# A change to a kernel

A Trainium2 kernel in raw Bass. Each change is traced through the code before it is run; then its result is given, and at the end why.

## The inputs

From the reference program:

~~~python
kernel_name = 'mk_metaformer_d1_conv_nhwc128_r2_3d5edc'
_drawn_inputs = setup_inputs
def setup_inputs(seed: int=0):
    np.random.seed(seed)
    _w = jnp.asarray
    def _rec_inputs():
        import jax
        import jax.numpy as jnp
        _gk = jax.random.key(seed)
        x = -0.0003972 + 0.9999 * jax.random.normal(jax.random.fold_in(_gk, 1), (1, 160, 160, 64), jnp.float32)
        return x
    x = _rec_inputs()
    def _L0_conv_setup():
        import jax, jax.numpy as jnp
        import numpy as np
        B, N, D, H, DH = (1, 160, 64, 4, 32)
        INNER = H * DH
        key = jax.random.key(seed)
        ks = jax.random.split(key, 7)
        sd = D ** (-0.5)
        return {'pairwise_repr': jax.random.normal(ks[0], (B, N, N, D), dtype=jnp.float32), 'mask': jnp.ones((B, N), dtype=bool), 'Wq': jax.random.normal(ks[1], (D, INNER), dtype=jnp.float32) * sd, 'Wk': jax.random.normal(ks[2], (D, INNER), dtype=jnp.float32) * sd, 'Wv': jax.random.normal(ks[3], (D, INNER), dtype=jnp.float32) * sd, 'Wg': jax.random.normal(ks[4], (D, INNER), dtype=jnp.float32) * sd, 'Wo': jax.random.normal(ks[5], (INNER, D), dtype=jnp.float32) * INNER ** (-0.5), 'Wb': jax.random.normal(ks[6], (D, H), dtype=jnp.float32) * sd}
    _L0_conv_all = _L0_conv_setup()
    _L0_conv_in = {k: v for k, v in _L0_conv_all.items() if k in ('mask', 'Wq', 'Wk', 'Wv', 'Wg', 'Wo', 'Wb')}
    del _L0_conv_all
    def _L0_ffn_setup():
        import jax, jax.numpy as jnp
        import numpy as np
        B, N, D, C, E, K = (8, 4096, 64, 64, 8, 2)
        key = jax.random.key(seed)
        k0, k1, k2 = jax.random.split(key, 3)
        x = jax.random.normal(k0, (B, N, D), dtype=jnp.float32)
        router_w = jax.random.normal(k1, (D, E), dtype=jnp.float32) * 0.05
        router_b = jnp.zeros((E,), dtype=jnp.float32)
        expert_w = jax.random.normal(k2, (E, D, C), dtype=jnp.float32) * (1.0 / np.sqrt(D))
        expert_b = jnp.zeros((E, C), dtype=jnp.float32)
        return {'x': x, 'router_w': router_w, 'router_b': router_b, 'expert_w': expert_w, 'expert_b': expert_b}
    _L0_ffn_all = _L0_ffn_setup()
    _L0_ffn_in = {k: v for k, v in _L0_ffn_all.items() if k in ('router_w', 'router_b', 'expert_w', 'expert_b')}
    del _L0_ffn_all
    return {'x': x, 'L0_conv_mask': _L0_conv_in['mask'], 'L0_conv_Wq': _L0_conv_in['Wq'], 'L0_conv_Wk': _L0_conv_in['Wk'], 'L0_conv_Wv': _L0_conv_in['Wv'], 'L0_conv_Wg': _L0_conv_in['Wg'], 'L0_conv_Wo': _L0_conv_in['Wo'], 'L0_conv_Wb': _L0_conv_in['Wb'], 'L0_ffn_router_w': _L0_ffn_in['router_w'], 'L0_ffn_router_b': _L0_ffn_in['router_b'], 'L0_ffn_expert_w': _L0_ffn_in['expert_w'], 'L0_ffn_expert_b': _L0_ffn_in['expert_b']}
def setup_inputs(seed=0):
    import zlib
    import numpy as np
    out = dict(_drawn_inputs(seed))
    spreads = {'L0_ffn_router_b': (0.0, 0.1), 'L0_ffn_expert_b': (0.0, 0.1)}
    factors = {}
    for name, (base, spread) in spreads.items():
        noise = np.random.default_rng([zlib.crc32(name.encode()), seed]).standard_normal(out[name].shape)
        drawn = base * np.exp(spread * noise) if base else spread * noise
        out[name] = jnp.asarray(drawn.astype(out[name].dtype))
    for name, factor in factors.items():
        out[name] = (out[name] * factor).astype(out[name].dtype)
    return out
~~~

## The kernel

This version passes the check below. Parts that the changes do not touch are left out, as marked.

~~~python
from contextlib import ExitStack
import concourse.bass as bass
from concourse import mybir
ALU = mybir.AluOpType
ACT = mybir.ActivationFunctionType
AX = mybir.AxisListType
F32 = mybir.dt.float32
F16 = mybir.dt.float16
P = 128
N = 160
D = 64
H = 4
DH = 32
E = 8
RG = 4
# ... lines 16 to 21 stand in the diff
UP = 16.0
SCALE = DH ** -0.5
EPS1, EPS2 = 1e-6, 1e-5
FAR = 1e30
ROOT_D = float(D) ** 0.5
def need(eng, sem, value):
    if isinstance(value, int) and value <= 0:
        return
    eng.wait_ge(sem, value)
def build(nc, x, WqT, WkT, Wv, Wg, Wo, Wb, router_w, router_b, expert_w, expert_b, mask, out):
    with ExitStack() as ctx:
        def sb(name, shape, dt=F32):
            return ctx.enter_context(nc.sbuf_tensor(name, shape, dt))
        def sem(name):
            return ctx.enter_context(nc.semaphore(name))
        ps_scores = [[ctx.enter_context(nc.psum_tensor(f"ps_scores{a}{b}", [P, 512], F32))
                      for b in range(2)] for a in range(2)]
        ps_y = ctx.enter_context(nc.psum_tensor("ps_y", [P, 512], F32))
        ps_pt = ctx.enter_context(nc.psum_tensor("ps_pt", [P, 512], F32))
# ... lines 41 to 58 stand in the diff
        eb_raw = sb("eb_raw", [P, T, D])
        eb_hi = sb("eb_hi", [P, T, D], F16)
        eb_diff = sb("eb_diff", [P, T, D])
        eb_sel = sb("eb_sel", [P, T, D], F16)
        is_lo = sb("is_lo", [P, 2])
        bias32 = sb("bias32", [P, NT, N])
# ... lines 65 to 83 stand in the diff
        v_main = [sb(f"v_main{a}", [P, RG, P]) for a in range(2)]
        v_bd = [sb(f"v_bd{a}", [P, RG, H, DH]) for a in range(2)]
        gate = [sb(f"gate{a}", [P, TG]) for a in range(2)]
# ... lines 87 to 98 left out
        x1 = [sb(f"x1_{a}", [P, T, D]) for a in range(2)]
# ... lines 100 to 108 left out
        add2 = [sb(f"add2{a}", [P, 2, D]) for a in range(2)]
        ymix = sb("ymix", [P, T, D])
# ... lines 111 to 125 stand in the diff
        rinv_done, pnm_done, pnr_done, tr_done = sem("rinv_done"), sem("pnm_done"), sem("pnr_done"), sem("tr_done")
        alpha_done, beta_done, ptm_done, ptb_done = sem("alpha_done"), sem("beta_done"), sem("ptm_done"), sem("ptb_done")
        v_done, v_evac, vr_done, vr_evac = sem("v_done"), sem("v_evac"), sem("vr_done"), sem("vr_evac")
        g_done, g_evac = sem("g_done"), sem("g_evac")
        av_done, og_done, ogh_done, ogl_done = sem("av_done"), sem("og_done"), sem("ogh_done"), sem("ogl_done")
        wo_done, x1_done = sem("wo_done"), sem("x1_done")
        ln2A, ln2P, ln2S, hi2_ready, lo2_ready = sem("ln2A"), sem("ln2P"), sem("ln2S"), sem("hi2_ready"), sem("lo2_ready")
        t2_done, xs2_done = sem("t2_done"), sem("xs2_done")
        rt_done, lg_done, rt_step, rt_exp = sem("rt_done"), sem("lg_done"), sem("rt_step"), sem("rt_exp")
# ... lines 135 to 137 left out
        res_stored = [sem(f"res_stored{a}") for a in range(2)]
        x_flat = x.rearrange("a r j d -> (a r j d)")
        out_flat = out.rearrange("a r j d -> (a r j d)")
        b_flat = b_dram.rearrange("r h j -> (r h j)")
        tokens = lambda flat, start: flat[bass.ds(start, TG * D)].rearrange("(p t d) -> p t d", p=P, t=T)
        KE = ctx.enter_context(nc.Block())
        def pairs_loop(eng, body, first, end):
            with eng.Fori(0, (end - first) // 2) as i:
                body(i * 2 + first, first % 2)
# ... lines 147 to 157 stand in the diff
            step(2, 0, (1, 1, 1, 0, 1))
            pairs_loop(eng, lambda n, a: step(n, a, (1, 1, 1, 1, 1)), 3, GROUPS - 1)
            step(GROUPS - 1, 1, (1, 1, 1, 1, 0))
            step(GROUPS, 0, (0, 1, 1, 1, 0))
            step(GROUPS + 1, 1, (0, 0, 1, 1, 0))
# ... lines 163 to 171 stand in the diff
                ld(w_raw[rows, V0:V0 + 128], Wv)
# ... lines 173 to 235 stand in the diff
                load_res(g, a)
                store(g - 4, a)
# ... lines 238 to 246 left out
        def _(pool):
# ... lines 248 to 252 left out
            pool.memset(eps2[:], D * EPS2).then_inc(const_ready, 1)
            pool.memset(c_stack[:], 0.0).then_inc(const_ready, 1)
            pool.memset(is_lo[:], 0.0).then_inc(const_ready, 1)
            for e in range(E):
                pool.memset(order[:, :, e], float(E - e)).then_inc(const_ready, 1)
            pool.wait_ge(const_ready, 16)
            pool.affine_select(out=ident[:], in_=ident[:], compare_op=ALU.not_equal, fill=1.0, base=0,
                               pattern=[[-1, P]], channel_multiplier=1).then_inc(const_ready, 1)
            pool.affine_select(out=is_lo[:, 0:1], in_=is_lo[:, 0:1], compare_op=ALU.is_gt, fill=1.0, base=80,
# ... lines 262 to 278 stand in the diff
                pool.wait_ge(rinv_done, 4 * g + r + 1)
                need(pool, beta_done, 4 * g + r - 1)
                pool.tensor_tensor(pn_main[a][:], probs[a][:, 0:H, 0:P],
                                   rinv[a][:, 0:H].unsqueeze(2).broadcast_to([P, H, P]), ALU.mult).then_inc(pnm_done, 1)
            def og_low(g, r):
                pool.wait_ge(ogh_done, 4 * g + r + 1)
                pool.tensor_tensor(og_lo[:, N * r:N * r + N], og[:, N * r:N * r + N], og_hi[:, N * r:N * r + N],
                                   ALU.subtract).then_inc(ogl_done, 1)
            def mix(g, t):
# ... lines 288 to 291 left out
                pool.tensor_tensor(add2[a][:], add1[a][:, 0:2, :], add1[a][:, 2:4, :], ALU.add).then_inc(mix_step, 1)
# ... lines 293 to 295 left out
                pool.tensor_tensor(ymix[:, t, :], add2[a][:, 0, :], add2[a][:, 1, :], ALU.add).then_inc(mix_step, 1)
            def step(n, a, do):
                att, wo, ex, fin, _ = do
                for r in range(RG):
# ... lines 300 to 306 stand in the diff
                    if r == 2 and fin: mix(n - 3, 3)
                    if r == 2 and fin: mix(n - 3, 4)
# ... lines 309 to 332 stand in the diff
                act.wait_ge(max_done, 8 * n + 2 * r + u + 1)
                need(act, pnm_done, 4 * n + r - 1)
                need(act, pnr_done, 2 * (4 * n + r - 1))
# ... lines 336 to 364 left out
            def tanh_gate(n, a, c):
                act.wait_ge(g_done, 2 * n + c + 1)
                need(act, og_done, 4 * (n - 1))
                act.activation(gate[a][:, CH * c:CH * c + CH], ps_m[:, 0:CH], ACT.Tanh,
                               scale=0.5 / UP).then_inc(g_evac, 1)
# ... lines 370 to 373 left out
            def router_exp(g):
                act.wait_ge(rt_step, 21 * g + 12)
                act.activation(rs[:, 5, :], rs[:, 4, :], ACT.Exp, scale=1.0 / UP).then_inc(rt_exp, 1)
            def keep_coef(g):
                act.wait_ge(ct_done, g + 1)
                act.activation(c_t[:], ps_m16[:, 0:P], ACT.Copy).then_inc(ct_evac, 1)
            def step(n, a, do):
                att, wo, ex, fin, more = do
                for r in range(RG):
                    g1, r1, on1 = back(n, r, 1, do)
                    g2, r2, on2 = back(n, r, 2, do)
# ... lines 385 to 391 stand in the diff
                    if r == 2 and more: y_high(n + 1, 0, 1)
                    if att: exp(n, r, 0)
                    if r == 2 and ex: keep_xs2(n - 2)
                    if on2: pt_alpha(g2, r2)
                    if r == 0 and att: y_high(n, 1, 1)
# ... lines 397 to 403 stand in the diff
                    if on3: og_high(g3, r3)
                    if r == 0 and att: tanh_gate(n, a, 1)
                    if r == 3 and ex: router_exp(n - 2)
# ... lines 407 to 410 left out
        def _(dve):
            made = [0]
            def prep(ins):
# ... lines 414 to 479 stand in the diff
                dve.wait_ge(s_done, i + 1)
                dve.tensor_reduce(negmax[a][:, k0:k1],
                                  ps_scores[a][u][:, 0:(k1 - k0) * N].rearrange("i (k j) -> i k j", j=N),
                                  AX.X, ALU.max, negate=True).then_inc(max_done, 1)
# ... lines 484 to 504 left out
            def gated(n, r, a):
# ... lines 506 to 509 left out
                dve.scalar_tensor_tensor(out=og[:, N * r:N * r + N], in0=gate[a][:, N * r:N * r + N], scalar=1.0,
                                         in1=ps_o[:, 0:N], op0=ALU.add, op1=ALU.mult).then_inc(og_done, 1)
            def keep_v_rest(n, a):
                dve.wait_ge(vr_done, n + 1)
                need(dve, av_done, 4 * (n - 1))
                dve.tensor_tensor(v_bd[a][:],
                                  ps_m[:, 0:RG * DH].rearrange("j (r e) -> j r e", r=RG).unsqueeze(2).broadcast_to([P, RG, H, DH]),
                                  headmask[:].unsqueeze(1).unsqueeze(3).broadcast_to([P, RG, H, DH]),
# ... lines 518 to 529 stand in the diff
                flat = coef[:].rearrange("p t e -> p (t e)")
                for k in steps:
                    if k == 0:
                        dve.wait_ge(rt_done, g + 1)
                        tt(L, ps_m[:, 0:T * E].rearrange("p (t e) -> p t e", t=T), rb[:], ALU.add).then_inc(lg_done, 1)
# ... lines 535 to 573 left out
            def finish(g, a):
# ... lines 575 to 579 left out
                dve.scalar_tensor_tensor(out=res[a][:], in0=yall[:], scalar=1.0 / UP, in1=x1[a][:],
                                         op0=ALU.mult, op1=ALU.add).then_inc(res_done, 1)
            def step(n, a, do):
                att, wo, ex, fin, more = do
                b = 1 - a
                for r in range(RG):
                    g1, r1, on1 = back(n, r, 1, do)
                    g2, r2, on2 = back(n, r, 2, do)
                    g3, r3, on3 = back(n, r, 3, do)
                    if att: row_max(n, r, 0)
# ... lines 590 to 596 stand in the diff
                    if r == 2 and more: y_low(n + 1, 0, 1)
                    if r == 3 and ex: route(n - 2, range(4, 7))
                    if att: row_max(n, r, 1)
                    if r == 0 and att: keep_v_rest(n, a)
                    if r == 1 and fin: weigh(n - 3, 2)
                    if r == 3 and ex: route(n - 2, range(7, 9))
                    if r == 3 and wo: attention_out(n - 1, b)
                    if r == 3 and ex: route(n - 2, range(9, 13))
# ... lines 605 to 611 stand in the diff
                    if r == 1 and more: y_low(n + 1, 0, 0)
                    if r == 2 and more: y_low(n + 1, 0, 3)
                    if r == 1 and fin: weigh(n - 3, 4)
                    if r == 2 and ex: route(n - 2, range(0, 1))
                    if r == 3 and ex: route(n - 2, range(13, 22))
                    if r == 3 and ex: weigh(n - 2, 0)
            for h in range(H):
                y_low(0, 0, h)
            run_steps(dve, step)
# ... lines 621 to 652 stand in the diff
                    pe.wait_ge(xs_loaded[a], 16 * g + 32 - 16 * a)
                need(pe, ylo_done, i)
                cols = xs[a][:, CH * c:CH * c + CH]
                mm(ps_y[:, 0:CH], lhsT=g_hi[:, h, :], rhs=cols, start=True, stop=False)
                mm(ps_y[:, 0:CH], lhsT=g_lo[:, h, :], rhs=cols, start=False, stop=True).then_inc(y_done, 1)
            def scores(n, r, u, a):
# ... lines 659 to 661 left out
                full, part = xs[a][:, N * r:N * r + N], xs_mask[a][:, N * r:N * r + N]
# ... lines 663 to 711 left out
            def project_v(n, a):
                take_m(v_evac, n + 1)
                for r in range(RG):
                    cols = xs[a][:, N * r:N * r + P]
                    mm(ps_m[:, P * r:P * r + P], lhsT=cols, rhs=w_hi[:, V0:V0 + P], start=True, stop=False)
                    last = mm(ps_m[:, P * r:P * r + P], lhsT=cols, rhs=w_lo[:, V0:V0 + P], start=False, stop=True)
                last.then_inc(v_done, 1)
            def project_v_rest(n, a):
                take_m(vr_evac, n + 1)
                for r in range(RG):
                    cols = xs[a][:, N * r + P:N * r + N]
                    for h in range(H):
                        o = ps_m[32 * h:32 * h + 32, DH * r:DH * r + DH]
                        mm(o, lhsT=cols, rhs=w_hi[:, V0 + DH * h:V0 + DH * h + DH], start=True, stop=False)
                        last = mm(o, lhsT=cols, rhs=w_lo[:, V0 + DH * h:V0 + DH * h + DH], start=False, stop=True)
                last.then_inc(vr_done, 1)
            def project_gate(n, a, c):
                take_m(g_evac, 2 * n + c + 1)
                cols = xs[a][:, CH * c:CH * c + CH]
                mm(ps_m[:, 0:CH], lhsT=w_hi[:, G0:G0 + P], rhs=cols, start=True, stop=False)
# ... lines 732 to 738 stand in the diff
                for t in range(T):
                    mm(ps_m[:, E * t:E * t + E], lhsT=xs2[:, t, :], rhs=w_hi[:, R0:R0 + E], start=True, stop=False)
                    last = mm(ps_m[:, E * t:E * t + E], lhsT=xs2[:, t, :], rhs=w_lo[:, R0:R0 + E], start=False, stop=True)
                last.then_inc(rt_done, 1)
            def project_out(g):
                take_m(x1_done, g + 1)
                pe.wait_ge(ogl_done, 4 * g + 4)
                for t in range(T):
# ... lines 747 to 749 left out
                    last = mm(o, lhsT=og_lo[:, t:TG:T], rhs=w_hi[:, O0:O0 + D], start=False, stop=True)
# ... lines 751 to 765 left out
            def step(n, a, do):
                att, wo, ex, fin, more = do
                b = 1 - a
                if not isinstance(n, int) or n >= 3: reader[:] = prod_done, 5 * (n - 3) + 1
                elif n == 2: reader[:] = x1_done, n - 1
                elif n == 1: reader[:] = g_evac, 2 * n
                for r in range(RG):
                    g2, r2, on2 = back(n, r, 2, do)
                    g3, r3, on3 = back(n, r, 3, do)
                    if att: scores(n, r, 0, a)
                    if r == 0 and att: project_v(n, a)
                    if r == 1 and fin: experts(n - 3, 1)
                    if r == 2 and fin: turn_coef(n - 3)
                    if r == 0 and att: y_of(n, 1, 0, a)
                    if r == 1 and att: y_of(n, 1, 3, a)
                    if r == 2 and more: y_of(n + 1, 0, 1, b)
                    if att: scores(n, r, 1, a)
                    if r == 0 and att: project_v_rest(n, a)
                    if r == 1 and fin: experts(n - 3, 2)
                    if r == 2 and ex: turn2(n - 2, a)
                    if r == 3 and wo: project_out(n - 1)
                    if on2: alpha(g2, r2)
                    if r == 0 and att: y_of(n, 1, 1, a)
                    if r == 2 and more: y_of(n + 1, 0, 2, b)
                    if on2: beta(g2, r2)
                    if r == 0 and att: project_gate(n, a, 0)
                    if r == 1 and fin: experts(n - 3, 3)
                    if r == 2 and fin: expert_bias(n - 3)
                    if on3: attend(g3, r3, a if r == 3 else b, on2)
                    if r == 0 and att: y_of(n, 1, 2, a)
                    if r == 1 and more: y_of(n + 1, 0, 0, b)
                    if r == 2 and more: y_of(n + 1, 0, 3, b)
                    if r == 0 and att: project_gate(n, a, 1)
                    if r == 1 and fin: experts(n - 3, 4)
                    if r == 2 and ex: router(n - 2)
                    if r == 3 and ex: experts(n - 2, 0)
# ... lines 802 to 825 left out
~~~

## The check

Each version is built for the chip and then run in the instruction-level simulator with its race detector on. The run must end, and the outputs must be finite and agree with the reference within bounds. A version can fail by a data race, a semaphore race, a deadlock, NaN or inf, wrong values, a read of memory that it has not written, or a refusal by the build. The simulator fills memory that was never written with NaN and refuses most reads of bytes that still belong to an earlier tile.

## Change 1, to the kernel above

~~~diff
--- before.py
+++ after.py
@@ -16,6 +16,8 @@
 TG = RG * N
 T = TG // P
 GROUPS = N // RG
+PAIRS = GROUPS // 2
+T2 = 2 * T
 REST = N - P
 CH = TG // 2
 NT = H + 1
@@ -41,18 +43,18 @@
         ps_o = ctx.enter_context(nc.psum_tensor("ps_o", [P, 512], F32))
         ps_m = ctx.enter_context(nc.psum_tensor("ps_m", [P, 512], F32))
         ps_m16 = ps_m[:].bitcast(F16)
+        turned16 = [[ps_m16, ps_pt[:].bitcast(F16)], [ps_scores[0][k][:].bitcast(F16) for k in range(2)]]
+        ps_bias = [ps_y, ps_o]
         ident = sb("ident", [P, P])
         ident16 = sb("ident16", [P, P], F16)
         headmask = sb("headmask", [P, H])
-        half = sb("half", [P, T])
-        eps1, eps2 = sb("eps1", [P, T]), sb("eps2", [P, T])
+        half = sb("half", [P, T2])
+        eps1, eps2 = sb("eps1", [P, T2]), sb("eps2", [P, T2])
         order = sb("order", [P, T, E])
         w_raw = sb("w_raw", [P, 844])
-        w_up = sb("w_up", [P, 844])
         w_hi = sb("w_hi", [P, 844], F16)
         w_lo = sb("w_lo", [P, 844], F16)
         qk_raw = sb("qk_raw", [P, 2, P])
-        g_up = sb("g_up", [P, H, P])
         g_hi = sb("g_hi", [P, H, P], F16)
         g_lo = sb("g_lo", [P, H, P], F16)
         rb = sb("rb", [P, T, E])
@@ -65,19 +67,20 @@
         bias_hi = sb("bias_hi", [P, NT, N], F16)
         bias_lo = sb("bias_lo", [P, NT, N], F16)
         V0, G0, X0, R0, B0, O0 = 0, 128, 256, 768, 776, 780
-        xin = [sb(f"xin{a}", [P, T, D]) for a in range(2)]
-        ln_s = [sb(f"ln_s{a}", [P, 4, T]) for a in range(2)]
-        xc = [sb(f"xc{a}", [P, T, D]) for a in range(2)]
-        sq = [sb(f"sq{a}", [P, T, D]) for a in range(2)]
-        xn = [sb(f"xn{a}", [P, T, D]) for a in range(2)]
-        hl = [sb(f"hl{a}", [P, T, 2, D], F16) for a in range(2)]
-        ln_v = [sb(f"ln_v{a}", [P, T]) for a in range(2)]
+        xin = [sb(f"xin{a}", [P, T2, D]) for a in range(2)]
+        ln_s = [sb(f"ln_s{a}", [P, 4, T2]) for a in range(2)]
+        xc = [sb(f"xc{a}", [P, T2, D]) for a in range(2)]
+        sq = [sb(f"sq{a}", [P, T2, D]) for a in range(2)]
+        xn = [sb(f"xn{a}", [P, T2, D]) for a in range(2)]
+        hl = [sb(f"hl{a}", [P, T2, 2, D], F16) for a in range(2)]
+        ln_v = [sb(f"ln_v{a}", [P, T2]) for a in range(2)]
+        xs_pair = [sb(f"xs_pair{a}", [P, 2 * TG], F16) for a in range(2)]
         xs_all = sb("xs_all", [P, GROUPS * TG], F16)
         wb = sb("wb", [P, 2, 32], F16)
         mask_u8 = sb("mask_u8", [P, N], mybir.dt.uint8)
         pen = sb("pen", [P, N])
         xs_mask = [sb(f"xs_mask{a}", [P, TG], F16) for a in range(2)]
-        b_stage = [sb(f"b_stage{a}", [P, N]) for a in range(2)]
+        b_stage = [sb(f"b_stage{a}", [P, 2, N]) for a in range(2)]
         xs = [sb(f"xs{a}", [P, TG], F16) for a in range(2)]
         y_hi = [sb(f"y_hi{c}", [P, H, CH], F16) for c in range(2)]
         y_lo = [sb(f"y_lo{c}", [P, H, CH], F16) for c in range(2)]
@@ -111,15 +114,15 @@
         yall = sb("yall", [P, T, D])
         res = [sb(f"res{a}", [P, T, D]) for a in range(2)]
         b_dram = nc.dram_tensor("bias_scratch", [N, 32, N], F32, kind="Internal").ap()
-        w_loaded, const_ready = sem("w_loaded"), sem("const_ready")
-        wprep, gprod_done, w_ready = sem("wprep"), sem("gprod_done"), sem("w_ready")
+        wb_loaded, w_loaded, const_ready = sem("wb_loaded"), sem("w_loaded"), sem("const_ready")
+        wprep, wb_ready, gprod_done, w_ready = sem("wprep"), sem("wb_ready"), sem("gprod_done"), sem("w_ready")
         x_loaded = [sem(f"x_loaded{a}") for a in range(2)]
         sq_done, sq2_done = sem("sq_done"), sem("sq2_done")
         lnA, lnP, lnS, hi_ready, lo_ready = sem("lnA"), sem("lnP"), sem("lnS"), sem("hi_ready"), sem("lo_ready")
         t1_done, xs_made, b_done, b_evac = sem("t1_done"), sem("xs_made"), sem("b_done"), sem("b_evac")
         xs_kept = [sem(f"xs_kept{a}") for a in range(2)]
         b_written = [sem(f"b_written{a}") for a in range(2)]
-        b_loaded, b_ready = sem("b_loaded"), sem("b_ready")
+        b_loaded, b_ready = [sem(f"b_loaded{k}") for k in range(2)], sem("b_ready")
         xs_loaded = [sem(f"xs_loaded{a}") for a in range(2)]
         y_done, yhi_done, ylo_done = sem("y_done"), sem("yhi_done"), sem("ylo_done")
         s_done, max_done, exp_done = sem("s_done"), sem("max_done"), sem("exp_done")
@@ -147,11 +150,11 @@
                 body(i * 2 + (first + 1), 1 - first % 2)
         N_CONST = 16 + 1 + 2
         def run_phase1(eng, step):
-            step(0, 0, 1, 0, 0)
-            step(1, 1, 1, 1, 0)
-            pairs_loop(eng, lambda n, a: step(n, a, 1, 1, 1), 2, GROUPS)
-            step(GROUPS, 0, 0, 1, 1)
-            step(GROUPS + 1, 1, 0, 0, 1)
+            for n in range(5):
+                step(n, n % 2, (1, n >= 1, n >= 2, n >= 3))
+            pairs_loop(eng, lambda n, a: step(n, a, (1, 1, 1, 1)), 5, PAIRS - 1)
+            for n in range(PAIRS - 1, PAIRS + 3):
+                step(n, n % 2, (n < PAIRS, n - 1 < PAIRS, n - 2 < PAIRS, n - 3 < PAIRS))
         def run_steps(eng, step):
             step(0, 0, (1, 0, 0, 0, 1))
             step(1, 1, (1, 1, 0, 0, 1))
@@ -163,9 +166,27 @@
             step(GROUPS + 2, 0, (0, 0, 0, 1, 0))
         def back(n, r, k, do):
             return (n, r - k, do[0]) if r >= k else (n - 1, r - k + RG, do[1])
-        N_WLOAD = 2 * 5 + 3 + T + 3 * T + 1
+        N_WLOAD = 2 * 4 + 3 + T + 3 * T + 1
         @KE.sync
         def _(sp):
+            def at(g, size):
+                return g * size if isinstance(g, int) else sp.snap(g * size)
+            def load_x(m, a):
+                start = at(m, 2 * TG * D)
+                need(sp, lnA, 3 * m - 3)
+                sp.dma_start(xin[a][:], x_flat[bass.ds(start, 2 * TG * D)].rearrange("(p t d) -> p t d", p=P, t=T2)).then_inc(x_loaded[a], 16)
+            def keep_xs(m, a):
+                start = at(m, 2 * TG)
+                sp.wait_ge(xs_made, m + 1)
+                sp.dma_start(xs_all[:, bass.ds(start, 2 * TG)], xs_pair[a][:]).then_inc(xs_kept[a], 16)
+            def store_bias(m, a):
+                start = at(m, 2 * P * N)
+                sp.wait_ge(b_evac, m + 1)
+                sp.dma_start(b_flat[bass.ds(start, 2 * P * N)].rearrange("(k p j) -> p k j", k=2, p=P), b_stage[a][:]).then_inc(b_written[a], 16)
+            for m in range(2):
+                load_x(m, m)
+            for half_ in range(2):
+                sp.dma_start(w_raw[64 * half_:64 * half_ + 64, B0:B0 + 4], Wb).then_inc(wb_loaded, 16)
             ld = lambda dst, src: sp.dma_start(dst, src).then_inc(w_loaded, 16)
             for half_ in range(2):
                 rows = slice(64 * half_, 64 * half_ + 64)
@@ -173,63 +194,57 @@
                 ld(w_raw[rows, G0:G0 + 128], Wg)
                 ld(w_raw[rows, X0:X0 + 512].rearrange("p (e c) -> p e c", e=E), expert_w.rearrange("e d c -> d e c"))
                 ld(w_raw[rows, R0:R0 + 8], router_w)
-                ld(w_raw[rows, B0:B0 + 4], Wb)
+            load_x(2, 0)
             ld(w_raw[:, O0:O0 + 64], Wo)
             ld(qk_raw[:, 0, :], WqT)
             ld(qk_raw[:, 1, :], WkT)
+            keep_xs(0, 0)
+            load_x(3, 1)
             for t in range(T):
                 ld(rb[:, t, :], router_b.rearrange("(a e) -> a e", a=1).broadcast_to([P, E]))
             ld(mask_u8[D:P, :], mask.broadcast_to([P - D, N]))
+            keep_xs(1, 1)
+            store_bias(0, 0)
+            load_x(4, 0)
             sp.wait_ge(const_ready, 1)
             for t in range(T):
                 for part in range(3):
                     ld(eb_raw[40 * part + 8 * t:40 * part + 8 * t + 8, t, :], expert_b)
-            def at(g, size):
-                return g * size if isinstance(g, int) else sp.snap(g * size)
-            def load_x(g, a):
-                start = at(g, TG * D)
-                need(sp, lnA, 3 * g - 3)
-                sp.dma_start(xin[a][:], tokens(x_flat, start)).then_inc(x_loaded[a], 16)
-            def keep_xs(g, a):
-                start = at(g, TG)
-                sp.wait_ge(xs_made, g + 1)
-                sp.dma_start(xs_all[:, bass.ds(start, TG)], xs[a][:]).then_inc(xs_kept[a], 16)
-            def store_bias(g, a):
-                start = at(g, P * N)
-                sp.wait_ge(b_evac, g + 1)
-                sp.dma_start(b_flat[bass.ds(start, P * N)].rearrange("(r j) -> r j", j=N), b_stage[a][:]).then_inc(b_written[a], 16)
-            for g in range(2):
-                load_x(g, g)
-            def phase1(g, a):
-                load_x(g + 2, a)
-                keep_xs(g, a)
-                store_bias(g, a)
-            pairs_loop(sp, phase1, 0, GROUPS - 2)
-            for a in range(2):
-                keep_xs(GROUPS - 2 + a, a)
-                store_bias(GROUPS - 2 + a, a)
-            for a in range(2):
-                sp.wait_ge(b_written[a], 16 * (GROUPS // 2))
-            sp.dma_start(bias32[:, 0:H, :], b_dram[0:P, 0:H, :]).then_inc(b_loaded, 16)
-            for h in range(H):
-                sp.dma_start(bias32[32 * h:32 * h + 32, H, :], b_dram[P:N, h, :]).then_inc(b_loaded, 16)
+            def phase1(n, a):
+                keep_xs(n - 2, a)
+                store_bias(n - 3, 1 - a)
+                load_x(n + 1, 1 - a)
+            pairs_loop(sp, lambda n, a: phase1(n, a), 4, PAIRS - 2)
+            phase1(PAIRS - 2, 0)
+            for n in range(PAIRS - 1, PAIRS + 3):
+                if n - 2 < PAIRS: keep_xs(n - 2, n % 2)
+                store_bias(n - 3, 1 - n % 2)
+                if n == PAIRS:
+                    for a in range(2):
+                        sp.wait_ge(b_written[a], 16 * (P // (2 * RG) // 2))
+                    sp.dma_start(bias32[:, 0:H, :], b_dram[0:P, 0:H, :]).then_inc(b_loaded[0], 16)
             def load_xs(g, a):
                 start = at(g, TG)
                 need(sp, s_done, 8 * (g - 1))
                 sp.dma_start(xs[a][:], xs_all[:, bass.ds(start, TG)]).then_inc(xs_loaded[a], 16)
                 sp.dma_start(xs_mask[a][0:D, :], xs_all[0:D, bass.ds(start, TG)]).then_inc(xs_loaded[a], 16)
+            load_xs(0, 0)
+            load_xs(1, 1)
+            for a in range(2):
+                sp.wait_ge(b_written[a], 16 * (PAIRS // 2))
+            for h in range(H):
+                sp.dma_start(bias32[32 * h:32 * h + 32, H, :], b_dram[P:N, h, :]).then_inc(b_loaded[1], 16)
             def load_res(g, a):
                 start = at(g, TG * D)
                 need(sp, x1_done, g - 1)
-                sp.dma_start(xin[a][:], tokens(x_flat, start)).then_inc(x_loaded[a], 16)
+                sp.dma_start(xin[a][:, 0:T], tokens(x_flat, start)).then_inc(x_loaded[a], 16)
             def store(g, a):
                 start = at(g, TG * D)
                 sp.wait_ge(res_done, g + 1)
                 sp.dma_start(tokens(out_flat, start), res[a][:]).then_inc(res_stored[a], 16)
             for a in range(2):
-                sp.wait_ge(xs_kept[a], 16 * (GROUPS // 2))
+                sp.wait_ge(xs_kept[a], 16 * (PAIRS // 2))
             for g in range(2):
-                load_xs(g, g)
                 load_res(g, g)
             def phase2(g, a):
                 load_xs(g, a)
@@ -262,17 +277,17 @@
                                pattern=[[0, 1]], channel_multiplier=-1).then_inc(const_ready, 1)
             pool.affine_select(out=is_lo[:, 1:2], in_=is_lo[:, 1:2], compare_op=ALU.is_ge, fill=1.0, base=-80,
                                pattern=[[0, 1]], channel_multiplier=1).then_inc(const_ready, 1)
-            def ln_scale(g, a, sums, step, eps, own):
+            def ln_scale(g, a, w, sums, step, eps, own):
                 pool.wait_ge(sums, g + 1)
-                pool.tensor_tensor(ln_v[a][:], ln_s[a][:, 2, :], eps[:], ALU.add).then_inc(own, 1)
+                pool.tensor_tensor(ln_v[a][:, 0:w], ln_s[a][:, 2, 0:w], eps[:, 0:w], ALU.add).then_inc(own, 1)
                 pool.wait_ge(own, 3 * g + 1)
-                pool.tensor_tensor(ln_s[a][:, 3, :], ln_v[a][:], half[:], ALU.pow).then_inc(own, 1)
+                pool.tensor_tensor(ln_s[a][:, 3, 0:w], ln_v[a][:, 0:w], half[:, 0:w], ALU.pow).then_inc(own, 1)
                 pool.wait_ge(own, 3 * g + 2)
                 need(pool, step, g - 1)
-                pool.tensor_tensor(xn[a][:], xc[a][:], ln_s[a][:, 3, :].unsqueeze(2).broadcast_to([P, T, D]),
+                pool.tensor_tensor(xn[a][:, 0:w], xc[a][:, 0:w], ln_s[a][:, 3, 0:w].unsqueeze(2).broadcast_to([P, w, D]),
                                    ALU.mult).then_inc(own, 1)
-            def phase1(n, a, g0, g1, g2):
-                if g1: ln_scale(n - 1, 1 - a, lnS, lo_ready, eps1, lnP)
+            def phase1(n, a, do):
+                if do[1]: ln_scale(n - 1, 1 - a, T2, lnS, lo_ready, eps1, lnP)
             run_phase1(pool, phase1)
             def norm_main(g, r):
                 a = r % 2
@@ -300,7 +315,7 @@
                     if wo: og_low(n - 1, r)
                     g1, r1, on = back(n, r, 1, do)
                     if on: norm_main(g1, r1)
-                    if r == 0 and ex: ln_scale(n - 2, a, ln2S, lo2_ready, eps2, ln2P)
+                    if r == 0 and ex: ln_scale(n - 2, a, T, ln2S, lo2_ready, eps2, ln2P)
                     if r == 0 and fin: mix(n - 3, 0)
                     if r == 1 and fin: mix(n - 3, 1)
                     if r == 1 and fin: mix(n - 3, 2)
@@ -309,24 +324,26 @@
             run_steps(pool, step)
         @KE.scalar
         def _(act):
-            def square(g, a, src_done, sums, own):
+            def square(g, a, w, src_done, sums, own):
                 act.wait_ge(src_done, 3 * g + 3)
                 need(act, sums, g - 1)
-                act.activation(sq[a][:], xc[a][:], ACT.Square).then_inc(own, 1)
-            def high(g, a, scaled, transposed, before, own):
+                act.activation(sq[a][:, 0:w], xc[a][:, 0:w], ACT.Square).then_inc(own, 1)
+            def high(g, a, w, scaled, transposed, own):
                 act.wait_ge(scaled, 3 * g + 3)
-                need(act, transposed, before)
-                act.activation(hl[a][:, :, 0, :], xn[a][:], ACT.Copy, scale=ROOT_D).then_inc(own, 1)
-            def make_xs(g, a):
-                act.wait_ge(t1_done, g + 1)
-                need(act, b_done, g)
-                need(act, xs_kept[a], 8 * g - 8 * a)
-                act.activation(xs[a][:].rearrange("c (p t) -> c t p", t=T),
-                               ps_m16[:, 0:TG].rearrange("c (t p) -> c t p", t=T), ACT.Copy).then_inc(xs_made, 1)
-            def phase1(n, a, g0, g1, g2):
-                if g0: square(n, a, lnA, lnS, sq_done)
-                if g2: make_xs(n - 2, a)
-                if g1: high(n - 1, 1 - a, lnP, t1_done, n - 2, hi_ready)
+                need(act, transposed, g - 1)
+                act.activation(hl[a][:, 0:w, 0, :], xn[a][:, 0:w], ACT.Copy, scale=ROOT_D).then_inc(own, 1)
+            def make_xs(m, a):
+                act.wait_ge(t1_done, m + 1)
+                need(act, b_done, m - 1)
+                need(act, xs_kept[a], 8 * m - 8 * a)
+                for k in range(2):
+                    i = act.activation(xs_pair[a][:].rearrange("c (p t) -> c t p", t=T2)[:, T * k:T * k + T],
+                                       turned16[a][k][:, 0:TG].rearrange("c (t p) -> c t p", t=T), ACT.Copy)
+                i.then_inc(xs_made, 1)
+            def phase1(n, a, do):
+                if do[2]: make_xs(n - 2, a)
+                if do[0]: square(n, a, T2, lnA, lnS, sq_done)
+                if do[1]: high(n - 1, 1 - a, T2, lnP, t1_done, hi_ready)
             run_phase1(act, phase1)
             def exp(n, r, u):
                 a, k0, k1 = r % 2, (0, 3)[u], (3, NT)[u]
@@ -385,7 +402,7 @@
                     g3, r3, on3 = back(n, r, 3, do)
                     if on1: exp(g1, r1, 1)
                     if r == 0 and att: keep_v(n, a)
-                    if r == 0 and ex: square(n - 2, a, ln2A, ln2S, sq2_done)
+                    if r == 0 and ex: square(n - 2, a, T, ln2A, ln2S, sq2_done)
                     if r == 2 and fin: keep_coef(n - 3)
                     if r == 0 and att: y_high(n, 1, 0)
                     if r == 1 and att: y_high(n, 1, 3)
@@ -397,7 +414,7 @@
                     if r == 2 and more: y_high(n + 1, 0, 2)
                     if on2: pt_beta(g2, r2)
                     if r == 0 and att: tanh_gate(n, a, 0)
-                    if r == 1 and ex: high(n - 2, a, ln2P, t2_done, n - 2, hi2_ready)
+                    if r == 1 and ex: high(n - 2, a, T, ln2P, t2_done, hi2_ready)
                     if r == 0 and att: y_high(n, 1, 2)
                     if r == 1 and more: y_high(n + 1, 0, 0)
                     if r == 2 and more: y_high(n + 1, 0, 3)
@@ -414,66 +431,78 @@
                 ins.then_inc(wprep, 1)
                 made[0] += 1
                 dve.wait_ge(wprep, made[0])
+            for c in range(2):
+                prep(dve.memset(y_lo[c][D:P, :, :], 32768.0))
+            prep(dve.memset(wb[:], 0.0))
             dve.wait_ge(const_ready, N_CONST)
-            dve.wait_ge(w_loaded, 16 * N_WLOAD)
-            prep(dve.tensor_copy(ident16[:], ident[:]))
             for h in range(H):
                 prep(dve.memset(headmask[32 * h:32 * h + 32, h:h + 1], 1.0 / UP))
-            prep(dve.tensor_scalar(w_up[:], w_raw[:], UP, None, ALU.mult))
-            prep(dve.tensor_copy(w_hi[:], w_up[:]))
-            prep(dve.tensor_tensor(w_lo[:], w_up[:], w_hi[:], ALU.subtract))
-            prep(dve.memset(wb[:], 0.0))
-            prep(dve.tensor_copy(wb[:, 0, 0:H], w_hi[:, B0:B0 + H]))
-            prep(dve.tensor_copy(wb[:, 1, 0:H], w_lo[:, B0:B0 + H]))
+            prep(dve.tensor_copy(ident16[:], ident[:]))
+            dve.wait_ge(wb_loaded, 32)
+            prep(dve.tensor_scalar(wb[:, 0, 0:H], w_raw[:, B0:B0 + H], UP, None, ALU.mult))
+            prep(dve.scalar_tensor_tensor(out=wb[:, 1, 0:H], in0=w_raw[:, B0:B0 + H], scalar=UP, in1=wb[:, 0, 0:H],
+                                          op0=ALU.mult, op1=ALU.subtract))
+            dve.nop().then_inc(wb_ready, 1)
+            def total(g, a, w, src, own):
+                dve.tensor_reduce(ln_s[a][:, 0, 0:w], src[a][:, 0:w], AX.X, ALU.add).then_inc(own, 1)
+            def mean(g, a, w, own):
+                dve.wait_ge(own, 3 * g + 1)
+                dve.tensor_scalar(ln_s[a][:, 1, 0:w], ln_s[a][:, 0, 0:w], -1.0 / D, None, ALU.mult).then_inc(own, 1)
+            def center(g, a, w, src, own, used_by_square, used_by_scale):
+                dve.wait_ge(own, 3 * g + 2)
+                need(dve, used_by_square, g - 1)
+                need(dve, used_by_scale, 3 * (g - 1))
+                dve.tensor_tensor(xc[a][:, 0:w], src[a][:, 0:w], ln_s[a][:, 1, 0:w].unsqueeze(2).broadcast_to([P, w, D]),
+                                  ALU.add).then_inc(own, 1)
+            def sum_squares(g, a, w, squared, scaled, own):
+                dve.wait_ge(squared, g + 1)
+                need(dve, scaled, 3 * (g - 1))
+                dve.tensor_reduce(ln_s[a][:, 2, 0:w], sq[a][:, 0:w], AX.X, ALU.add).then_inc(own, 1)
+            def low(g, a, w, high_done, own):
+                dve.wait_ge(high_done, g + 1)
+                dve.scalar_tensor_tensor(out=hl[a][:, 0:w, 1, :], in0=xn[a][:, 0:w], scalar=ROOT_D, in1=hl[a][:, 0:w, 0, :],
+                                         op0=ALU.mult, op1=ALU.subtract).then_inc(own, 1)
+            def phase1(n, a, do):
+                if do[0]:
+                    dve.wait_ge(x_loaded[a], 8 * n + 16 - 8 * a)
+                    total(n, a, T2, xin, lnA)
+                if do[1]: sum_squares(n - 1, 1 - a, T2, sq_done, lnP, lnS)
+                if do[0]: mean(n, a, T2, lnA)
+                if do[2]: low(n - 2, a, T2, hi_ready, lo_ready)
+                if do[0]: center(n, a, T2, xin, lnA, sq_done, lnP)
+                if do[3]:
+                    dve.wait_ge(b_done, n - 2)
+                    need(dve, b_written[1 - a], 8 * (n - 3) - 8 * (1 - a))
+                    dve.tensor_scalar(b_stage[1 - a][:], ps_bias[1 - a][:, 0:2 * N].rearrange("p (k j) -> p k j", k=2),
+                                      1.0 / UP, None, ALU.mult).then_inc(b_evac, 1)
+            run_phase1(dve, phase1)
+            dve.wait_ge(w_loaded, 16 * N_WLOAD)
+            prep(dve.tensor_scalar(w_hi[:, 0:B0], w_raw[:, 0:B0], UP, None, ALU.mult))
+            prep(dve.tensor_scalar(w_hi[:, O0:O0 + D], w_raw[:, O0:O0 + D], UP, None, ALU.mult))
+            prep(dve.scalar_tensor_tensor(out=w_lo[:, 0:B0], in0=w_raw[:, 0:B0], scalar=UP, in1=w_hi[:, 0:B0],
+                                          op0=ALU.mult, op1=ALU.subtract))
+            prep(dve.scalar_tensor_tensor(out=w_lo[:, O0:O0 + D], in0=w_raw[:, O0:O0 + D], scalar=UP, in1=w_hi[:, O0:O0 + D],
+                                          op0=ALU.mult, op1=ALU.subtract))
             dve.wait_ge(gprod_done, 1)
-            for h in range(H):
-                prep(dve.tensor_scalar(g_up[:, h, :], ps_scores[h // 2][h % 2][:, 0:P], SCALE * UP, None, ALU.mult))
-            prep(dve.tensor_copy(g_hi[:], g_up[:]))
-            prep(dve.tensor_tensor(g_lo[:], g_up[:], g_hi[:], ALU.subtract))
+            g_of = ps_scores[1][0][:].rearrange("p (h c) -> p h c", h=H)
+            prep(dve.tensor_scalar(g_hi[:], g_of, SCALE * UP, None, ALU.mult))
+            prep(dve.scalar_tensor_tensor(out=g_lo[:], in0=g_of, scalar=SCALE * UP, in1=g_hi[:], op0=ALU.mult, op1=ALU.subtract))
+            prep(dve.tensor_scalar(pen[D:P, :], mask_u8[D:P, :], -1.0, 65504.0, ALU.add, ALU.mult))
+            for a in range(2):
+                prep(dve.tensor_copy(xs_mask[a][D:P, :].rearrange("p (r j) -> p r j", r=RG),
+                                     pen[D:P, :].unsqueeze(1).broadcast_to([P - D, RG, N])))
+            dve.nop().then_inc(w_ready, 1)
             prep(dve.tensor_scalar(rb[:], rb[:], UP, None, ALU.mult))
-            prep(dve.tensor_scalar(eb_raw[:], eb_raw[:], UP, None, ALU.mult))
-            prep(dve.tensor_copy(eb_hi[:], eb_raw[:]))
-            prep(dve.tensor_tensor(eb_diff[:], eb_raw[:], eb_hi[:], ALU.subtract))
+            prep(dve.tensor_scalar(eb_hi[:], eb_raw[:], UP, None, ALU.mult))
+            prep(dve.scalar_tensor_tensor(out=eb_diff[:], in0=eb_raw[:], scalar=UP, in1=eb_hi[:], op0=ALU.mult, op1=ALU.subtract))
             prep(dve.tensor_scalar(eb_diff[:], eb_diff[:], is_lo[:, 0:1], None, ALU.mult))
             prep(dve.scalar_tensor_tensor(out=eb_sel[:], in0=eb_hi[:], scalar=is_lo[:, 1:2], in1=eb_diff[:],
                                           op0=ALU.mult, op1=ALU.add))
-            prep(dve.tensor_scalar(pen[D:P, :], mask_u8[D:P, :], -1.0, 65504.0, ALU.add, ALU.mult))
-            for a in range(2):
-                for r in range(RG):
-                    prep(dve.tensor_copy(xs_mask[a][D:P, N * r:N * r + N], pen[D:P, :]))
-                prep(dve.memset(y_lo[a][D:P, :, :], 32768.0))
-            dve.nop().then_inc(w_ready, 1)
-            def center(g, a, src, own, used_by_square, used_by_scale):
-                dve.tensor_reduce(ln_s[a][:, 0, :], src[a][:], AX.X, ALU.add).then_inc(own, 1)
-                dve.wait_ge(own, 3 * g + 1)
-                dve.tensor_scalar(ln_s[a][:, 1, :], ln_s[a][:, 0, :], -1.0 / D, None, ALU.mult).then_inc(own, 1)
-                dve.wait_ge(own, 3 * g + 2)
-                need(dve, used_by_square, g - 1)
-                need(dve, used_by_scale, 3 * (g - 1))
-                dve.tensor_tensor(xc[a][:], src[a][:], ln_s[a][:, 1, :].unsqueeze(2).broadcast_to([P, T, D]),
-                                  ALU.add).then_inc(own, 1)
-            def sum_squares(g, a, squared, scaled, own):
-                dve.wait_ge(squared, g + 1)
-                need(dve, scaled, 3 * (g - 1))
-                dve.tensor_reduce(ln_s[a][:, 2, :], sq[a][:], AX.X, ALU.add).then_inc(own, 1)
-            def low(g, a, high_done, own):
-                dve.wait_ge(high_done, g + 1)
-                dve.scalar_tensor_tensor(out=hl[a][:, :, 1, :], in0=xn[a][:], scalar=ROOT_D, in1=hl[a][:, :, 0, :],
-                                         op0=ALU.mult, op1=ALU.subtract).then_inc(own, 1)
-            def phase1(n, a, g0, g1, g2):
-                if g2: low(n - 2, a, hi_ready, lo_ready)
-                if g1: sum_squares(n - 1, 1 - a, sq_done, lnP, lnS)
-                if g0:
-                    dve.wait_ge(x_loaded[a], 8 * n + 16 - 8 * a)
-                    center(n, a, xin, lnA, sq_done, lnP)
-                if g2:
-                    dve.wait_ge(b_done, n - 1)
-                    need(dve, b_written[a], 8 * (n - 2) - 8 * a)
-                    dve.tensor_scalar(b_stage[a][:], ps_y[:, 0:N], 1.0 / UP, None, ALU.mult).then_inc(b_evac, 1)
-            run_phase1(dve, phase1)
-            dve.wait_ge(b_loaded, 16 * 5)
-            prep(dve.tensor_copy(bias_hi[:], bias32[:]))
-            dve.tensor_tensor(bias_lo[:], bias32[:], bias_hi[:], ALU.subtract).then_inc(b_ready, 1)
+            for k, part in enumerate((slice(0, H), slice(H, NT))):
+                dve.wait_ge(b_loaded[k], (16, 16 * H)[k])
+                prep(dve.tensor_copy(bias_hi[:, part], bias32[:, part]))
+                prep(dve.tensor_tensor(bias_lo[:, part], bias32[:, part], bias_hi[:, part], ALU.subtract))
+            dve.nop().then_inc(b_ready, 1)
             def row_max(n, r, u):
                 a, k0, k1 = r % 2, (0, 3)[u], (3, NT)[u]
                 i = 8 * n + 2 * r + u
@@ -518,12 +547,14 @@
                                   ALU.mult).then_inc(vr_evac, 1)
             def attention_out(g, a):
                 dve.wait_ge(wo_done, g + 1)
-                dve.wait_ge(x_loaded[a], 8 * GROUPS + 8 * g + 16 - 8 * a)
+                dve.wait_ge(x_loaded[a], 4 * GROUPS + 8 * g + 16 - 8 * a)
                 need(dve, res_done, g - 1)
                 dve.scalar_tensor_tensor(out=x1[a][:], in0=ps_m[:, 0:T * D].rearrange("p (t d) -> p t d", t=T),
-                                         scalar=0.5 / UP, in1=xin[a][:], op0=ALU.mult, op1=ALU.add).then_inc(x1_done, 1)
+                                         scalar=0.5 / UP, in1=xin[a][:, 0:T], op0=ALU.mult, op1=ALU.add).then_inc(x1_done, 1)
                 dve.wait_ge(x1_done, g + 1)
-                center(g, a, x1, ln2A, sq2_done, ln2P)
+                total(g, a, T, x1, ln2A)
+                mean(g, a, T, ln2A)
+                center(g, a, T, x1, ln2A, sq2_done, ln2P)
             wide = lambda v: v.unsqueeze(2).broadcast_to([P, T, E])
             def route(g, steps):
                 L, tt, red = lg[:], dve.tensor_tensor, dve.tensor_reduce
@@ -590,7 +621,7 @@
                     if r == 1 and fin: weigh(n - 3, 1)
                     if r == 3 and ex: route(n - 2, range(1, 4))
                     if on1: norm_rest(g1, r1)
-                    if r == 0 and ex: sum_squares(n - 2, a, sq2_done, ln2P, ln2S)
+                    if r == 0 and ex: sum_squares(n - 2, a, T, sq2_done, ln2P, ln2S)
                     if on2: turn_rest(g2, r2)
                     if r == 0 and att: y_low(n, 1, 0)
                     if r == 1 and att: y_low(n, 1, 3)
@@ -605,7 +636,7 @@
                     if r == 0 and att: y_low(n, 1, 1)
                     if r == 2 and more: y_low(n + 1, 0, 2)
                     if r == 1 and fin: weigh(n - 3, 3)
-                    if r == 1 and ex: low(n - 2, a, hi2_ready, lo2_ready)
+                    if r == 1 and ex: low(n - 2, a, T, hi2_ready, lo2_ready)
                     if r == 2 and fin: finish(n - 3, b)
                     if on3: gated(g3, r3, a if r == 3 else b)
                     if r == 0 and att: y_low(n, 1, 2)
@@ -621,32 +652,35 @@
         @KE.tensor
         def _(pe):
             mm = pe.matmul
-            pe.wait_ge(const_ready, N_CONST)
+            def turn(slabs, a, banks):
+                for t in range(slabs):
+                    last = pe.transpose(banks[t // T][:, P * (t % T):P * (t % T) + P],
+                                        hl[a][:, t, :, :].rearrange("p s d -> p (s d)"), ident16[:])
+                return last
+            def bias_of(m, a):
+                need(pe, b_evac, m - 1)
+                pe.wait_ge(xs_made, m + 1)
+                for k in range(2):
+                    for r in range(RG):
+                        cols = xs_pair[a][:, N * (RG * k + r):N * (RG * k + r) + N]
+                        o = ps_bias[a][32 * r:32 * r + 32, N * k:N * k + N]
+                        mm(o, lhsT=wb[:, 0, :], rhs=cols, start=True, stop=False)
+                        last = mm(o, lhsT=wb[:, 1, :], rhs=cols, start=False, stop=True)
+                last.then_inc(b_done, 1)
+            def phase1(n, a, do):
+                if do[3]: bias_of(n - 3, 1 - a)
+                if do[2]:
+                    need(pe, xs_made, n - 3)
+                    pe.wait_ge(lo_ready, n - 1)
+                    turn(T2, a, turned16[a]).then_inc(t1_done, 1)
+            pe.wait_ge(wb_ready, 1)
+            run_phase1(pe, phase1)
             pe.wait_ge(w_loaded, 16 * N_WLOAD)
             for h in range(H):
-                last = mm(ps_scores[h // 2][h % 2][:, 0:P], lhsT=qk_raw[32 * h:32 * h + 32, 0, :],
+                last = mm(ps_scores[1][0][:, P * h:P * h + P], lhsT=qk_raw[32 * h:32 * h + 32, 0, :],
                           rhs=qk_raw[32 * h:32 * h + 32, 1, :], start=True, stop=True)
             last.then_inc(gprod_done, 1)
             pe.wait_ge(w_ready, 1)
-            def turn(g, a, split, done):
-                pe.wait_ge(split, g + 1)
-                for t in range(T):
-                    last = pe.transpose(ps_m16[:, P * t:P * t + P], hl[a][:, t, :, :].rearrange("p s d -> p (s d)"), ident16[:])
-                last.then_inc(done, 1)
-            def bias_of(g, a):
-                need(pe, b_evac, g)
-                pe.wait_ge(xs_made, g + 1)
-                for r in range(RG):
-                    cols = xs[a][:, N * r:N * r + N]
-                    mm(ps_y[32 * r:32 * r + 32, 0:N], lhsT=wb[:, 0, :], rhs=cols, start=True, stop=False)
-                    last = mm(ps_y[32 * r:32 * r + 32, 0:N], lhsT=wb[:, 1, :], rhs=cols, start=False, stop=True)
-                last.then_inc(b_done, 1)
-            def phase1(n, a, g0, g1, g2):
-                if g2:
-                    need(pe, xs_made, n - 2)
-                    turn(n - 2, a, lo_ready, t1_done)
-                    bias_of(n - 2, a)
-            run_phase1(pe, phase1)
             def y_of(g, c, h, a):
                 i = 8 * g + 4 * c + h
                 if c == 0 and h == 0:
@@ -732,7 +766,8 @@
                 mm(ps_m[:, 0:CH], lhsT=w_lo[:, G0:G0 + P], rhs=cols, start=False, stop=True).then_inc(g_done, 1)
             def turn2(g, a):
                 take_m(xs2_done, g + 1)
-                turn(g, a, lo2_ready, t2_done)
+                pe.wait_ge(lo2_ready, g + 1)
+                turn(T, a, [ps_m16]).then_inc(t2_done, 1)
             def router(g):
                 take_m(lg_done, g + 1)
                 pe.wait_ge(xs2_done, g + 1)
~~~

### Trace

1. Hunks in order.
 - Constants: PAIRS = 20, T2 = 10.
 - PSUM: `turned16[0]` = ps_m, ps_pt; `turned16[1]` = ps_scores[0][0], [0][1]; `ps_bias` = ps_y, ps_o.
 - SBUF: w_up and g_up go; xin, ln_s, xc, sq, xn, hl, ln_v, b_stage double; xs_pair is new.
 - Semaphores: wb_loaded and wb_ready are new, b_loaded is split in two.
 - Phase 1 runs over 20 pairs in four stages; SP interleaves weight loads, x loads, keeps and bias stores.
 - SP loads bias rows 0:128 early, and xs groups 0 and 1 early.
 - Pool and ACT take a width w; `make_xs` is two activations.
 - DVE: weight preparation moves behind phase 1; w_ready is raised before rb and eb_*.
 - Phase 2: x_loaded base is 4 * GROUPS, `high` waits for g-1.
 - PE: phase 1 comes first, and the four gprod matmuls share ps_scores[1][0].

2. Load counts. Each half issues Wv, Wg, expert_w, router_w: 8. Then 3 + 5 + 1 + 15 gives 32, and `N_WLOAD = 2 * 4 + 3 + T + 3 * T + 1` is 32. wb_loaded gets two increments of 16 against a wait for 32. Both match.

3. Does SP block early? It issues load_x(0), load_x(1) and Wb before any wait. load_x(2) needs lnA 3 (DVE step 0). keep_xs(0) needs xs_made 1, from ACT step 2, which needs DVE step 2, which needs x 2, issued already. load_x(3) precedes keep_xs(1); store_bias(0) needs b_evac 1 from DVE step 3, whose x 3 is issued. load_x(4) needs lnA 9, from step 2. The loop runs n = 4..17 with a = 0 first, then 18: keep(n-2), store(n-3), load(n+1). At n = 17 it loads pair 18, at 18 pair 19. No cycle there.

4. The other engines at a middle step n. PE: bias_of(n-3) needs xs_made n-2 (ACT step n-1) and b_evac n-4. The turn of n-2 needs lo_ready n-1, made by DVE in step n after hi_ready n-1 from ACT step n-1. ACT make_xs(n-2) needs t1_done n-1. DVE bias evacuation needs b_done n-2, produced before PE's turn. Pool scale(n-1) needs lnS n from the same DVE step. Steps 0..4, loop 5..18, then 19..22 cover pairs 0..19. This drains.

5. Buffer reuse by parity. xc: sq_done n-1 and lnP 3(n-1) cover pair n-2. hl: t1_done g-1 covers the transpose of g-2. turned16: `need(pe, xs_made, n - 3)` covers make_xs(n-4). ps_bias: b_evac m-1 covers m-2. xs_pair: b_done m-1 and xs_kept 8m-8a cover m-2. Phase 2's looser `high` value also covers hl of g-2; for g = 0 and 1, ACT has already met t1_done 20 in make_xs(19).

6. Layout. Pair token = 10p + t; slab t = 5k + t' lands at column 10p + 5k + t', token order. Columns N*(4k+r) select the row. Bias output occupies columns 0..319 of one bank. The second `start=True` in a quadrant clears bits and not data (the Trainium skill on PSUM), and the k = 0 sum is complete, so it stands. DRAM `(k p j)` matches 8 rows of 32 x 160.

7. Could the early bias read pass its wait on wrong increments? At n = 20 stores 16 and 17 are issued while the wait is for 128. DVE evacuates 16 only after b_written[0] >= 128, and 17 only after b_written[1] >= 128; SP waited for those evacuations. Stores 0..15 had landed.

8. load_xs(0) and load_xs(1) run before the final xs_kept wait. Both read pair 0. make_xs(19) follows xs_kept[1] >= 144 and make_xs(18) follows xs_kept[0] >= 144; SP has met xs_made 20. Pair 0 is landed. Group 0 and 1 raise xs_loaded to 32 each. Phase 2 x_loaded starts from 160, so 176 for g = 0 and 1 is right.

9. Weights and late constants. w_hi and w_lo columns 776..779 stay unwritten; the printed readers use V0, G0, R0 and O0, and wb replaces B0. eb_sel is now written after w_ready but before b_ready. The lines holding any b_ready wait are left out, but the expert stage lies behind the DVE queue's phase 2 semaphores. The fused multiply-subtract takes at most one PSUM input. Net SBUF growth is about 14 KiB; the total cannot be formed. The initial value of `reader` is left out too.

10. make_xs increments only on the second activation. ScalarE's queue is strict FIFO, and PE waits on that increment. ps_m, ps_pt and ps_scores[0] are free once bias_of(19) has met xs_made 20.

11. gprod. Before: `ps_scores[h // 2][h % 2][:, 0:P]`, one bank per head. After: `ps_scores[1][0][:, P * h:P * h + P]`. The lhsT and rhs are `qk_raw[32 * h:32 * h + 32, ...]`, K = 32 starting at partitions 0, 32, 64, 96: four row tiles. Each writes all 128 partitions, so all four quadrants of the same bank. Does queue order keep them apart? The Trainium skill on TensorE says matmuls in distinct row groups run concurrently, starting about 4 ns apart, though completing in order.

12. The Trainium skill on PSUM says different row tiles may not access one bank at the same time, that software must order them, and that such writes raise PSUM_COLLISION or give wrong sums. Between the four matmuls there is no wait; only the last carries gprod_done. The DVE wait orders the reader, not the writers among themselves. The suspicion stays open and becomes a finding. Columns are disjoint and no group accumulates, so values would be right if the writes were serial.

13. Weighing. The pipeline, counts, layout and reuse close on printed lines. The remaining fault is the bank shared by four row tiles, met once after phase 1 on every schedule; whether the detector credits TensorE's in-order completion as ordering is the main uncertainty. The forecast is a PSUM bank conflict, by a modest margin.

Verdict before the run: it fails with a data race (chance of passing: 50 in 100).

### Result

The version failed with a data race.

~~~text
PsumBankConflict: PSUM bank conflict (core 0): PE WRITE(ps_scores10) and the earlier PE WRITE(ps_scores10) both use PSUM bank 2, partitions 0-31, and nothing orders them: the earlier instruction is PE instruction #521 and engine PE is only synchronized with PE instructions through #504. PSUM collision: two Tensor Engine matmuls from different row tiles (stationary operands at SBUF partitions 0 and 32, tiling mode 32x128) write the same PSUM bank quadrant (partitions 0-127 and 0-127) without ordering. The PE array runs different row tiles of one tiling mode concurrently; on trn2 this is NRT error 1004 (PSUM_COLLISION) at 4 or more fp32 columns per matmul and silently wrong sums at 1-2 columns.
Prior Instruction I-3733 :  PE Matmult wait:S[w_loaded]>=512 out=[dt.float32@ps_scores10_set:[[512, 128], [1, 128]]] in=[dt.float32@qk_raw_set+128:[[256, 32], [1, 128]], dt.float32@qk_raw_set:[[256, 32], [1, 128]]] start_tensor_calc=True stop_tensor_calc=True tile_size=(32, 128) tile_position=(0, 0) 
Current Instruction I-3734 :  PE Matmult out=[dt.float32@ps_scores10_set+128:[[512, 128], [1, 128]]] in=[dt.float32@qk_raw_set+8320:[[256, 32], [1, 128]], dt.float32@qk_raw_set+8192:[[256, 32], [1, 128]]] start_tensor_calc=True stop_tensor_calc=True tile_size=(32, 128) tile_position=(32, 0) 
~~~

## Trying a fix

Steps 11 and 12 found this fault. PE WRITE(ps_scores10) meets the earlier PE WRITE(ps_scores10) in bank 2: I-3733 at tile_position (0, 0), I-3734 at (32, 0), with PE synchronized only through #504. A repair must supply completion waits between the four products.

~~~diff
--- before.py
+++ after.py
@@ -484,5 +484,5 @@
             prep(dve.scalar_tensor_tensor(out=w_lo[:, O0:O0 + D], in0=w_raw[:, O0:O0 + D], scalar=UP, in1=w_hi[:, O0:O0 + D],
                                           op0=ALU.mult, op1=ALU.subtract))
-            dve.wait_ge(gprod_done, 1)
+            dve.wait_ge(gprod_done, H)
             g_of = ps_scores[1][0][:].rearrange("p (h c) -> p h c", h=H)
             prep(dve.tensor_scalar(g_hi[:], g_of, SCALE * UP, None, ALU.mult))
@@ -678,7 +678,7 @@
             pe.wait_ge(w_loaded, 16 * N_WLOAD)
             for h in range(H):
-                last = mm(ps_scores[1][0][:, P * h:P * h + P], lhsT=qk_raw[32 * h:32 * h + 32, 0, :],
-                          rhs=qk_raw[32 * h:32 * h + 32, 1, :], start=True, stop=True)
-            last.then_inc(gprod_done, 1)
+                mm(ps_scores[1][0][:, P * h:P * h + P], lhsT=qk_raw[32 * h:32 * h + 32, 0, :],
+                   rhs=qk_raw[32 * h:32 * h + 32, 1, :], start=True, stop=True).then_inc(gprod_done, 1)
+                pe.wait_ge(gprod_done, h + 1)
             pe.wait_ge(w_ready, 1)
             def y_of(g, c, h, a):
~~~

Each product now raises gprod_done, and PE waits for that count before it issues the next row tile, so no two writes to ps_scores[1][0] overlap. DVE waits for H = 4, the full count, and the single-bank layout stays. No printed line uses gprod_done elsewhere, and no cycle arises because each wait follows its own increment. The main risk is a later fault in phase 2 that the first one hid, such as the left-out initial value of reader. Chance of passing: 85 in 100.

The patched version passed the check.

The pass confirms that a completion wait between the row tiles cures the fault; the patched version was not run on a chip. Completion waits are not the only possible repair, as "must supply" above suggests: a bank for each row tile, as in the old code, also keeps the writes apart. The patch gives up the overlap of the four products and keeps the single bank and the two reads through `g_of`. The wait after the fourth product adds no order that counts: `w_ready` already follows DVE's wait for `H`. No other printed place needs mending.

## Why change 1 failed

The rule that decides the case stands in the message and in the Trainium skill on PSUM: different row tiles must not write one bank and quadrant at the same time, and software must order them. In-order completion does not help, because such matmuls overlap. The old code used the same row tiles, but `ps_scores[h // 2][h % 2]` gave each head its own bank. A chip would be harmed: at 128 fp32 columns per matmul the skill gives error 1004.

The trace in hindsight. The forecast was right. Step 11 set the four row tiles beside the shared bank, and step 12 found no wait among the writers. Whether in-order completion counts as ordering stayed open until the run, as step 13 says; the result settles it: the detector does not credit queue order between writes from different row tiles of one tiling mode to one bank and quadrant.

Recounts agree: `N_WLOAD` 32, bias stores awaited to 128, x_loaded 160 then 176, xs_kept 144 for pairs 18 and 19, SBUF growth 14036 bytes.

The patched version's pass supports the pipeline closures of steps 3 to 8 in the simulator. Step 9 rested partly on left-out lines: the place of any `b_ready` wait, the initial `reader` and the full space total. None of them stopped the patched version.

To carry over. When matmul outputs are packed from separate PSUM banks into one, check the start partitions of lhsT and rhs: slices at 0, 32, 64 and 96 are different row tiles. Their writes, in one tiling mode, to one bank and quadrant need a completion wait or an explicit drain between them even when the columns are disjoint; row tiles that keep separate banks need none for this reason.
